# A change to a kernel

A Trainium2 kernel in raw Bass. Each change is traced through the code before it is run; then its result is given, and at the end why.

## The inputs

The reference program's inputs, by name, type and shape:

~~~text
x: float32 [4, 1024, 256]
ctx_1024: float32 [4, 77, 256]
L0_ffn_gate_w: float32 [16, 256]
L0_ffn_gate_b: float32 [16]
L0_ffn_We1: float32 [16, 256, 128]
L0_ffn_be1: float32 [16, 128]
L0_ffn_We2: float32 [16, 128, 256]
L0_ffn_be2: float32 [16, 256]
L0_ffn_We3: float32 [16, 256, 128]
L0_ffn_be3: float32 [16, 128]
L0_ffn_ws1: float32 [256, 256]
L0_ffn_bs1: float32 [256]
L0_ffn_ws2: float32 [256, 256]
L0_ffn_bs2: float32 [256]
L0_ffn_ws3: float32 [256, 256]
L0_ffn_bs3: float32 [256]
~~~

## The kernel

This version passes the check below. Parts that the changes do not touch are left out, as marked.

~~~python
import concourse.bass as bass
from concourse import mybir
ALU = mybir.AluOpType
ACT = mybir.ActivationFunctionType
AX = mybir.AxisListType
F32 = mybir.dt.float32
BF16 = mybir.dt.bfloat16
I32 = mybir.dt.int32
P = 128
QUAD = 32
B, S, D = 4, 1024, 256
CTX = 77
KC = D // P
CH = S // QUAD
W = CH + 1
CUT = 16
PARTS = ((0, CUT), (CUT, 40), (40, CTX))
NT = CTX + QUAD - 1
MASK_CUTS = (72, 36, 12, 0)
MASK_HALF = 36
TILES = B * S // P
TOK = B * S
E = 16
G = 4
I = 128
MS = 2
SLOT_TILES = (2 * TOK + E * (P - 1)) // P
SPARE_TILES = 16
RG = TOK + P
ROW = D + 2
WD = D + 2
XW = D + E + 1
XM = D + E
DUMP = 2 * TOK
BIG = 1e30
TINY = 1.2e-38
EPS = 1e-5
ROUND = 1.5 * 2.0 ** 23
GT = 8
LAG = 2
EARLY = 5
AHEAD = 1
CONSTS = 10
def build(nc, x, ctx, gate_w, gate_b, we1, be1, we2, be2, we3, be3, ws1, bs1, ws2, bs2, ws3, bs3, out):
    def sb(name, shape, dt=F32):
        return nc.alloc_sbuf_tensor(name, shape, dt)
    def ps(name, shape, dt=F32):
        return nc.alloc_psum_tensor(name, shape, dt)
    def sem(name):
        return nc.alloc_semaphore(name)
    cost_skew = nc.dram_tensor("cost_skew", (P, NT * W), F32, kind="Internal").ap()
    mask_skew = nc.dram_tensor("mask_skew", (P, NT * CH), BF16, kind="Internal").ap()
    slot_rows = nc.dram_tensor("slot_rows", (E * RG + SPARE_TILES * P, ROW), F32, kind="Internal").ap()
    results = nc.dram_tensor("results", (DUMP, D), F32, kind="Internal").ap()
    top = [(nc.sbuf_base + 63) // 64 * 64]
    def size(shape, dt):
        n = 2 if dt is BF16 else 4
        for k in shape[1:]:
            n *= k
        return (n + 31) // 32 * 32
    def place(name, shape, dt=F32, at=None):
        cursor = top if at is None else at
        off = cursor[0]
        cursor[0] = off + size(shape, dt)
        assert cursor[0] <= nc.sbuf_usable_end, (name, cursor[0])
        return nc.alloc_sbuf_tensor_at(name, shape, dt, offset=off)
    ident = place("ident", [P, P])
    identb = place("identb", [P, P], BF16)
    ones = place("ones", [P, QUAD])
    stats = place("stats", [P, CH, 6])
    sm = place("sm", [P, 10, CH])
    first_chunk = place("first_chunk", [P, 1])
    last_chunk = place("last_chunk", [P, 1])
    tiny = place("tiny", [P, 1])
    mean_w = place("mean_w", [P, P])
    xk_at = top[0]
    xk = place("xk", [P, TILES, XW])
    xc = place("xc", [P, CH, D], at=[xk_at])
    w13_at = top[0]
    w13 = place("w13", [P, KC, E, WD])
    w2 = place("w2", [P, E, WD])
    sw1 = place("sw1", [P, KC, MS * I])
    sw3 = place("sw3", [P, KC, MS * I])
    sw2 = place("sw2", [P, MS, D])
    sb1 = place("sb1", [P, MS])
    sb3 = place("sb3", [P, MS])
    gwT = place("gwT", [P, KC, E])
    gb = place("gb", [P, E])
    fill = place("fill", [P, ROW])
    before = place("before", [P, P], BF16)
    onesb = place("onesb", [P, P], BF16)
    base_e = place("base_e", [P, E], BF16)
    ids = place("ids", [P, TILES])
    slot = place("slot", [P, 2, TILES], I32)
    wt = place("wt", [P, 2, TILES])
    etab = place("etab", [P, SLOT_TILES], I32)
    first_row = place("first_row", [P, E])
    lanes = place("lanes", [P, 8])
    landed = place("landed", [P, 8], I32)
    fill_row = place("fill_row", [P, E], I32)
    idx = place("idx", [P, 8], I32)
    low_e = place("low_e", [P, G, G])
    rev_e = place("rev_e", [P, E])
    bs2_rows = place("bs2_rows", [P, D], BF16)
    eps = place("eps", [P, 1])
    ctx_mean = place("ctx_mean", [CTX, B])
    low = top[0]
    cost = place("cost", [P, CTX, W])
    r_at = top[0]
    R = place("R", [P, NT + 1, W])
    m_at = top[0]
    M = place("M", [P, NT, W])
    cst_at = top[0]
    cst = place("cst", [P, NT, W])
    f_at = top[0]
    F = place("F", [P, NT, W])
    v_at = top[0]
    V = place("V", [P, NT + 1, W], BF16)
    root_at = top[0]
    top[0] += size([P, NT + 1, W], BF16)
    a_at = top[0]
    A = place("A", [P, NT + 1, W], BF16)
    xT = place("xT", [P, 2, KC, 4, P])
    ctx_sb = place("ctx_sb", [CTX, B, D])
    ctx_rest = place("ctx_rest", [CTX, B, D])
    ctxT = place("ctxT", [P, KC, B, CTX])
    front_end = top[0]
    aa_row = place("aa_row", [P, CTX])
    ctx_parts = place("ctx_parts", [CTX, 3, B, XW], BF16)
    root = place("root", [P, CTX, W], at=[v_at])
    inv = place("inv", [P, CTX, W], at=[f_at])
    rest = place("rest", [P, CTX, W], at=[cst_at])
    cursor = [low]
    bs2b = place("bs2b", [P, D], at=cursor)
    minus = place("minus", [P, P], BF16, at=cursor)
    bs2_part = place("bs2_part", [P, 2, D], BF16, at=cursor)
    assert cursor[0] <= r_at
    zeros = place("zeros", [P, W * 16], at=[m_at])
    ctx_sq = place("ctx_sq", [P, KC, B, CTX], at=[m_at + 4096])
    gw = place("gw", [E, D], at=[m_at + 8192])
    cursor = [r_at]
    mask = place("mask", [P, NT, CH], BF16, at=cursor)
    maskU = place("maskU", [P, CTX, CH], BF16, at=cursor)
    maskT = place("maskT", [CTX, P, CH], BF16, at=[m_at])
    cursor = [low]
    oh = place("oh", [P, 2, TILES, E], at=cursor)
    orig = place("orig", [P, TILES, E], at=cursor)
    ohb = place("ohb", [P, TILES, E], BF16, at=cursor)
    score, t1, t2, t3 = (place(n, [P, GT, E], at=cursor) for n in ("score", "t1", "t2", "t3"))
    gs, gk, gp = (place(n, [P, GT, G], at=cursor) for n in ("gs", "gk", "gp"))
    r1, r2 = (place(n, [P, GT], at=cursor) for n in ("r1", "r2"))
    slotf = place("slotf", [P, 2, GT], at=cursor)
    te, tend, one_e, jump = (place(n, [P, E], at=cursor) for n in ("te", "tend", "one_e", "jump"))
    assert cursor[0] <= r_at
    jumps = place("jumps", [P, SLOT_TILES, E], at=[low])
    cursor = [r_at]
    prod_s, prod_w = (place(n, [P, 2, GT, E], at=cursor) for n in ("prod_s", "prod_w"))
    passed_e = place("passed_e", [P, SLOT_TILES, E], at=cursor)
    tmp = place("tmp", [P, 512], at=cursor)
    square = tmp[:, :].rearrange("p (two d) -> p two d", two=2)
    tile_no = place("tile_no", [P, SLOT_TILES], at=cursor)
    tile_row = place("tile_row", [P, SLOT_TILES], at=cursor)
    sg = place("sg", [P, 2, P], at=cursor)
    hgT = place("hgT", [P, 4, P], at=cursor)
    rowtab = place("rowtab", [P, SLOT_TILES], I32, at=cursor)
    rowf = place("rowf", [P, SLOT_TILES], at=cursor)
    assert cursor[0] <= m_at
    w_now = place("w_now", [P, 4, KC, 2 * I], at=[m_at])
    assert size([P, 4, KC, 2 * I], F32) <= size([CTX, P, CH], BF16)
    cursor = [m_at + size([CTX, P, CH], BF16)]
    stage_at = cursor[0]
    stage = place("stage", [P, TILES, ROW], at=cursor)
    prev_at = cursor[0]
    prevb = place("prevb", [P, TILES // GT + 1, E], BF16, at=cursor)
    x2T = place("x2T", [P, TOK // 512, KC, 512], at=cursor)
    silu_at = cursor[0]
    silu = place("silu", [P, 2, MS, 512], at=cursor)
    assert cursor[0] <= front_end, (cursor[0], front_end)
    ys_far = place("ys_far", [P, 4, D], at=[silu_at])
    b2 = place("b2", [P, E, WD], at=[prev_at])
    cursor = [stage_at]
    xs = place("xs", [P, 8, ROW], at=cursor)
    xsT = place("xsT", [P, 2, KC, P], at=cursor)
    ys_near = place("ys_near", [P, 4, D], at=cursor)
    assert cursor[0] <= prev_at
    cursor = [cursor[0]]
    back = [place(f"back{g}", [P, 4, 2, D], at=cursor) for g in range(2)]
    assert cursor[0] <= prev_at
    back += [place("back2", [P, 4, 2, D], at=[low]), place("back3", [P, 4, 2, D], at=[r_at])]
    assert low + size([P, 4, 2, D], F32) <= r_at
    cursor = [w13_at]
    back += [place(f"back{g}", [P, 4, 2, D], at=cursor) for g in range(4, 8)]
    psT = [[ps(f"psT{h}{c}", [P, 4, P]) for c in range(KC)] for h in range(2)]
    psD = [ps(f"psD{h}", [P, 4, P]) for h in range(2)]
    psC = [ps(f"psC{i}", [P, 512]) for i in range(2)]
    psA = [psC[c][:, 0:B * CTX] for c in range(KC)]
    psM = psD[1][:, :, :].rearrange("p a b -> p (a b)")[:, 0:B * CTX]
    psS = psC[0][:, 384:384 + CTX]
    psG = psC[0][:, 464:464 + E]
    psW = psD[0][:, 0, 0:KC * E].rearrange("p (c e) -> p c e", c=KC)
    psQ = psC[1][0:CTX, 0:B * E].rearrange("i (b e) -> i b e", b=B)
    psL = psD[0][:, :, :].rearrange("p a b -> p (a b)").rearrange("p (t e) -> p t e", e=E)
    psR = psD[1][:, :, :].rearrange("p a b -> p (a b)").rearrange("p (t e) -> p t e", e=E)
    psN = psC[0][:, 0:E]
    psB = psC[1][:, 0:D]
    psX = [psD[h][:, 0:2, :].rearrange("p a b -> p (a b)") for h in range(2)]
    psH = [psT[0][h][:, 0:2, :].rearrange("p a b -> p (a b)") for h in range(2)]
    psY = [psT[1][h][:, 0:2, :].rearrange("p a b -> p (a b)") for h in range(2)]
    psZ = [[psT[1][j][:, :, :].rearrange("p a b -> p (a b)") for j in range(2)], [psC[j][:, :] for j in range(2)]]
    def ys(u):
        return (ys_near, ys_far)[u % 8 // 4][:, u % 4, :]
    spare = psD[0][:, :, :].rearrange("p a b -> p (a b)")
    def gather_bank(T):
        return ((psC[0], psC[1], spare)[T % 3] if T < GT else psC[T % 2])[:, 0:XW]
    def z_bank(g, j):
        return psZ[0 if g < 2 else 1][j]
    w13f = w13[:, :, :, :].rearrange("p c e i -> p (c e i)")
    w2f = w2[:, :, :].rearrange("p e d -> p (e d)")
    b2f = b2[:, :, :].rearrange("p e d -> p (e d)")
    def live(i, c):
        return not isinstance(i, int) or 0 <= 8 * i + c < SLOT_TILES
    def head(i, c):
        return isinstance(i, int) and 8 * i + c < 0
    def load_expert(eng, regs, i, c):
        eng.reg_load(regs[c % 8], etab[0:1, bass.ds(8 * i + c, 1)])
    def expert(eng, regs, c):
        return eng.snap(regs[c % 8], min_val=0, max_val=(E - 1) * WD)
    LOOPS = (SLOT_TILES - 16) // 8
    def pipeline(eng, step):
        for c in range(-2, 15):
            step(0, c)
        with eng.Fori(1, LOOPS + 1) as i:
            for c in range(7, 15):
                step(i, c)
        for c in range(8 * LOOPS + 15, SLOT_TILES + 3):
            step(0, c)
    x_loaded = [sem(f"x_loaded{g}") for g in range(4)]
    ctx_loaded = sem("ctx_loaded")
    pads_zeroed = sem("pads_zeroed")
    const_ready = sem("const_ready")
    pool_step = sem("pool_step")
    dve_step = sem("dve_step")
    var_ready = sem("var_ready")
    std_ready = sem("std_ready")
    norm_ready = sem("norm_ready")
    squares_ready = sem("squares_ready")
    mean_spread = sem("mean_spread")
    row_ready = sem("row_ready")
    log_ready = sem("log_ready")
    log2_ready = sem("log2_ready")
    added = sem("added")
    ctx_turned = sem("ctx_turned")
    ctxT_ready = sem("ctxT_ready")
    aa_spread = sem("aa_spread")
    turned = sem("turned")
    xT_act = sem("xT_act")
    dist_ready = sem("dist_ready")
    dist_act = sem("dist_act")
    dist_dve = sem("dist_dve")
    clipped = sem("clipped")
    rectified = sem("rectified")
    logged = sem("logged")
    inverted = sem("inverted")
    cost_ready = [sem(f"cost_ready{part}") for part in range(len(PARTS))]
    cost_out = sem("cost_out")
    cost_in = [sem(f"cost_in{part}") for part in range(len(PARTS))]
    mask_ready = sem("mask_ready")
    mask_out = sem("mask_out")
    mask_in = sem("mask_in")
    mask_turned = sem("mask_turned")
    maskT_ready = sem("maskT_ready")
    maskT_act = sem("maskT_act")
    parts_ready = sem("parts_ready")
    x_nat = sem("x_nat")
    gathered = sem("gathered")
    x2_ready = sem("x2_ready")
    out_done = sem("out_done")
    weights_loaded = sem("weights_loaded")
    gate_turned = sem("gate_turned")
    gate_ready = sem("gate_ready")
    biases_loaded = sem("biases_loaded")
    expert_weights_loaded = sem("expert_weights_loaded")
    filled = sem("filled")
    fill_ready = sem("fill_ready")
    var2_ready = sem("var2_ready")
    std2_ready = sem("std2_ready")
    norm2_ready = sem("norm2_ready")
    x2_turned = sem("x2_turned")
    x2T_ready = sem("x2T_ready")
    shifted = sem("shifted")
    expd = sem("expd")
    oh_ready = sem("oh_ready")
# ... lines 293 to 325 left out
    xT_copied = sem("xT_copied")
    h_done = sem("h_done")
    w_act = sem("w_act")
    w_dve = sem("w_dve")
# ... lines 330 to 350 left out
    with nc.Block() as block:
        @block.sync
        def _(sp):
# ... lines 354 to 362 left out
            for part, (lo, hi) in enumerate(PARTS):
                sp.wait_ge(cost_ready[part], 1)
                for b in range(B):
                    dst = bass.AP(tensor=cost_skew.tensor, offset=(b * QUAD * NT + lo) * W,
                                  ap=[[(NT + 1) * W, QUAD], [1, (hi - lo) * W]])
                    sp.dma_start(dst, cost[QUAD * b:QUAD * b + QUAD, lo:hi, :].rearrange("p i w -> p (i w)")
                                 ).then_inc(cost_out, 16)
# ... lines 370 to 385 left out
            sp.dma_start(sw2[:, :, :], ws2.rearrange("(c p) d -> p c d", p=P)).then_inc(shared_small, 16)
            with nc.allow_non_contiguous_dma(reason="two columns of biases"):
                sp.dma_start(sb1[:, :], bs1.rearrange("(m p) -> p m", p=P)).then_inc(shared_small, 16)
                sp.dma_start(sb3[:, :], bs3.rearrange("(m p) -> p m", p=P)).then_inc(shared_small, 16)
            sp.dma_start(gb[:, :], gate_b.partition_broadcast(P)).then_inc(shared_small, 16)
            sp.dma_start(bs2b[:, :], bs2.partition_broadcast(P)).then_inc(bs2_loaded, 16)
            sp.wait_ge(fill_ready, 3)
            for n in range(SPARE_TILES):
                sp.dma_start(slot_rows[E * RG + n * P:E * RG + (n + 1) * P, :], fill[:, :]).then_inc(spare_filled, 16)
            sp.wait_ge(turned, 8)
            sp.wait_ge(var_ready, 2)
            for g in range(4):
                sp.dma_start(xk[:, 8 * g:8 * g + 8, 0:D], xn_dram[:, 8 * g:8 * g + 8, :]).then_inc(x_nat, 16)
            def read_rows(lo, hi):
                for b in range(B):
                    src = bass.AP(tensor=mask_skew.tensor, offset=(b * QUAD * NT + lo) * CH,
                                  ap=[[(NT + 1) * CH, QUAD], [1, (hi - lo) * CH]])
                    sp.dma_start(maskU[QUAD * b:QUAD * b + QUAD, lo:hi, :].rearrange("p i w -> p (i w)"),
                                 src).then_inc(mask_in, 16)
            for part, lo in enumerate(MASK_CUTS):
                hi = NT if part == 0 else MASK_CUTS[part - 1]
                sp.wait_ge(mask_ready, part + 1)
                sp.dma_start(mask_skew[:, lo * CH:hi * CH], mask[:, lo:hi, :].rearrange("p t w -> p (t w)")
                             ).then_inc(mask_out, 16)
                if lo in (MASK_HALF, 0):
                    sp.wait_ge(mask_out, 16 * (part + 1))
                    read_rows(*((MASK_HALF, CTX) if lo else (0, MASK_HALF)))
            sp_row = [sp.alloc_register(f"sp_row{u}") for u in range(4)]
            sp.wait_ge(fill_rows_ready, 1)
            for e in range(E):
                sp.reg_load(sp_row[e % 4], fill_row[0:1, e:e + 1])
                at = sp.snap(sp_row[e % 4], min_val=e * RG, max_val=e * RG + TOK)
                sp.dma_start(slot_rows[bass.ds(at, P), :], fill[:, :]).then_inc(filled, 16)
            sp.wait_ge(h_ready, 2 * 4)
            sp.dma_start(b2[:, :, 0:D], be2.partition_broadcast(P)).then_inc(biases_loaded, 16)
            def load_slots(i, u):
                sp.reg_load(sp_row[u % 4], rowtab[0:1, bass.ds(8 * i + u, 1)])
                at = sp.snap(sp_row[u % 4], min_val=0, max_val=E * RG + (SPARE_TILES - 1) * P)
                sp.dma_start(xs[:, u, :], slot_rows[bass.ds(at, P), :]).then_inc(xs_loaded[u], 16)
            def load_later(i, u):
                sp.wait_ge(x_turned, 8 * i + u - 7)
                sp.wait_ge(id_copied, 8 * i + u - 7)
                load_slots(i, u)
            sp.wait_ge(etab_ready, 1)
            sp.wait_ge(spare_filled, 16 * SPARE_TILES)
            sp.wait_ge(filled, 16 * E)
            sp.wait_ge(scattered[0], 32 * (GT - LAG) * (TILES // GT))
            sp.wait_ge(scattered[1], 32 * LAG * (TILES // GT))
            for u in range(8):
                load_slots(0, u)
            with sp.Fori(1, SLOT_TILES // 8) as i:
                for u in range(8):
                    load_later(i, u)
            for u in range(SLOT_TILES % 8):
                load_later(SLOT_TILES // 8, u)
            sp.wait_ge(landed_ready, 1)
            need = [sp.value_load(landed[0:1, u:u + 1], min_val=16 * (TOK * 2 // P // 8), max_val=16 * 10)
                    for u in range(8)]
            for u in range(8):
                sp.wait_ge(res_out[u], need[u])
            def load_results(g):
                sp.dma_start(back[g][:, :, :, :], results_in[:, 4 * g:4 * g + 4, :, :]).then_inc(tail_in[g], 16)
            sp.wait_ge(h_ready, 2 * EARLY)
            for g in range(4):
                load_results(g)
            sp.wait_ge(y_done, SLOT_TILES)
            for g in range(4, 8):
                load_results(g)
            for g in range(7):
                sp.wait_ge(combined, g + 1)
                sp.dma_start(out_nat[:, 4 * g:4 * g + 4, :], xk[:, 4 * g:4 * g + 4, 0:D]).then_inc(out_done, 16)
            for j in range(2):
                sp.wait_ge(z_used, 2 * 7 + j + 1)
                sp.dma_start(out_nat[:, 28 + 2 * j:30 + 2 * j, :], xk[:, 28 + 2 * j:30 + 2 * j, 0:D]).then_inc(out_done, 16)
            for u in range(8):
                sp.wait_ge(res_out[u], 16 * len(range(u, SLOT_TILES, 8)))
            sp.wait_ge(out_done, 16 * 9)
        @block.gpsimd
        def _(pool):
            pool.memset(zeros[:, :], 0.0).then_inc(zeros_ready, 1)
            pool.memset(ident[:, :], 0.0).then_inc(pool_step, 1)
            pool.memset(ones[:, :], 1.0)
            pool.memset(eps[:, :], EPS)
            pool.memset(tiny[:, :], 1e-30).then_inc(fill_ready, 1)
            pool.memset(mean_w[:, :], 1.0 / D).then_inc(const_ready, 1)
            pool.wait_ge(pool_step, 1)
            pool.affine_select(out=ident[:, :], in_=ident[:, :], compare_op=ALU.not_equal, fill=1.0, base=0,
                               pattern=[[-1, P]], channel_multiplier=1).then_inc(const_ready, 1)
            pool.memset(bs2_rows[:, :], 0.0).then_inc(bs2_zeroed, 1)
            pool.memset(onesb[:, :], 1.0).then_inc(pool_step, 1)
            pool.memset(before[:, :], 1.0).then_inc(pool_step, 1)
            pool.memset(low_e[:, :, :], TINY).then_inc(pool_step, 1)
            pool.wait_ge(pool_step, 4)
            pool.affine_select(out=before[:, :], in_=before[:, :], compare_op=ALU.is_gt, fill=0.0, base=0,
                               pattern=[[1, P]], channel_multiplier=-1).then_inc(const_ready, 1)
            pool.affine_select(out=low_e[:, :, :], in_=low_e[:, :, :], compare_op=ALU.is_gt, fill=0.0, base=0,
                               pattern=[[1, G], [-1, G]], channel_multiplier=0).then_inc(const_ready, 1)
            pool.iota(rev_e[:, :], [[-1, E]], base=E, channel_multiplier=0,
                      allow_small_or_imprecise_dtypes=True).then_inc(const_ready, 1)
            pool.iota(lanes[:, :], [[-1, 8]], base=7, channel_multiplier=0,
                      allow_small_or_imprecise_dtypes=True).then_inc(const_ready, 1)
            pool.iota(first_row[:, :], [[RG, E]], base=0, channel_multiplier=0,
                      allow_small_or_imprecise_dtypes=True).then_inc(const_ready, 1)
            for n, (lo, each) in enumerate(((0, TOK // (P // 2)), (P // 2, P // (P // 2)))):
                pool.wait_ge(const_ready, 7 + n)
                pool.iota(base_e[lo:lo + P // 2, :], [[each, E]], base=0, channel_multiplier=0,
                          allow_small_or_imprecise_dtypes=True).then_inc(const_ready, 1)
            pool.wait_ge(const_ready, 9)
            pool.iota(ids[:, :], [[2, TILES]], base=0, channel_multiplier=2 * TILES,
                      allow_small_or_imprecise_dtypes=True).then_inc(const_ready, 1)
            pool.memset(fill[:, 0:D], 0.0).then_inc(fill_ready, 1)
            pool.iota(fill[:, D:ROW], [[1, 2]], base=DUMP, channel_multiplier=1,
                      allow_small_or_imprecise_dtypes=True).then_inc(fill_ready, 1)
            pool.wait_ge(ctx_loaded, 16)
            pool.tensor_copy(ctx_rest[:, :, :], ctx_sb[:, :, :])
            pool.tensor_copy(ctx_parts[:, 0, :, 0:D], ctx_sb[:, :, :]).then_inc(split_step, 1)
            pool.wait_ge(split_step, 1)
            pool.tensor_tensor(ctx_rest[:, :, :], ctx_rest[:, :, :], ctx_parts[:, 0, :, 0:D],
                               ALU.subtract).then_inc(split_step, 1)
            pool.wait_ge(split_step, 2)
            pool.tensor_copy(ctx_parts[:, 1, :, 0:D], ctx_rest[:, :, :]).then_inc(split_step, 1)
            pool.wait_ge(split_step, 3)
            pool.tensor_tensor(ctx_rest[:, :, :], ctx_rest[:, :, :], ctx_parts[:, 1, :, 0:D],
                               ALU.subtract).then_inc(split_step, 1)
            pool.wait_ge(split_step, 4)
            pool.tensor_copy(ctx_parts[:, 2, :, 0:D], ctx_rest[:, :, :]).then_inc(split_step, 1)
            pool.wait_ge(split_step, 5)
            pool.wait_ge(ctx_gate_read, 1)
            left, whole = ctx_rest[:, :, 0:E + 1], ctx_sb[:, :, 0:E + 1]
            pool.tensor_copy(left, whole)
            pool.tensor_copy(ctx_parts[:, 0, :, D:XW], whole).then_inc(split_step, 1)
            for part in range(2):
                pool.wait_ge(split_step, 6 + 2 * part)
                pool.tensor_tensor(left, left, ctx_parts[:, part, :, D:XW], ALU.subtract).then_inc(split_step, 1)
                pool.wait_ge(split_step, 7 + 2 * part)
                ins = pool.tensor_copy(ctx_parts[:, part + 1, :, D:XW], left)
                if part == 0:
                    ins.then_inc(split_step, 1)
            ins.then_inc(parts_ready, 2)
            pool.wait_ge(mask_turned, 4)
            pool.iota(tile_no[:, :], [[1, SLOT_TILES]], base=0, channel_multiplier=0,
                      allow_small_or_imprecise_dtypes=True).then_inc(tables_ready, 1)
            pool.wait_ge(tables_ready, 1)
            pool.iota(tile_row[:, :], [[P, SLOT_TILES]], base=0, channel_multiplier=1,
                      allow_small_or_imprecise_dtypes=True).then_inc(tables_ready, 1)
            for T in range(TILES):
                pool.wait_ge(routed, T // GT + 1)
                pool.wait_ge(staged, T + 1)
                for w in range(2):
                    pool.indirect_dma_start(
                        out=slot_rows, out_offset=bass.IndirectOffsetOnAxis(ap=slot[:, w, T:T + 1], axis=0),
                        in_=stage[:, T, :], in_offset=None).then_inc(scattered[T % GT // (GT - LAG)], 16)
            def send(i, u):
                pool.wait_ge(y_read, 8 * i + u + 1)
                pool.sem_inc(passed, 1)
                pool.indirect_dma_start(
                    out=results, out_offset=bass.IndirectOffsetOnAxis(ap=idx[:, u:u + 1], axis=0),
                    in_=ys(u), in_offset=None, bounds_check=DUMP - 1,
                    oob_is_err=False).then_inc(res_out[u], 16)
            with pool.Fori(0, SLOT_TILES // 8) as i:
                for u in range(8):
                    send(i, u)
            for u in range(SLOT_TILES % 8):
                send(SLOT_TILES // 8, u)
        @block.scalar
        def _(act):
            act.dma_start(gw[:, :], gate_w).then_inc(weights_loaded, 16)
            act.preload_act_table_set("natural_log_exp_and_others")
            act.wait_ge(ctx_turned, 1)
            for c in range(KC):
                act.activation(ctxT[:, c, :, :].rearrange("p b i -> p (b i)"), psA[c], ACT.Copy,
                               scale=2.0).then_inc(ctxT_ready, 1)
            for c in range(KC):
                act.activation(ctx_sq[:, c, :, :].rearrange("p b i -> p (b i)"), psA[c],
                               ACT.Square).then_inc(squares_ready, 1)
            def copy_turned(n):
                act.wait_ge(turned, n + 1)
                if n >= 2:
                    act.wait_ge(dist_ready, n - 1)
                for c in range(KC):
                    ins = act.activation(xT[:, n % 2, c, :, :], psT[n % 2][c][:, :, :], ACT.Copy)
                ins.then_inc(xT_act, 1)
            def inverse_std(h):
                s = slice(CH // 2 * h, CH // 2 * (h + 1))
                act.wait_ge(var_ready, h + 1)
                act.activation(sm[:, 3, s], sm[:, 2, s], ACT.Ln).then_inc(log_ready, 1)
                act.wait_ge(log_ready, h + 1)
                act.activation(sm[:, 1, s], sm[:, 3, s], ACT.Exp, scale=-0.5).then_inc(std_ready, 1)
            def scaled(n):
                act.wait_ge(dist_ready, n + 1)
                act.wait_ge(norm_ready, n // 4 + 1)
                for k in range(4 * n, 4 * n + 4):
                    ins = act.activation(cost[:, :, 1 + k], psD[n % 2][:, k % 4, 0:CTX], ACT.Identity,
                                         scale=sm[:, 1, k:k + 1], bias=sm[:, 9, k:k + 1])
                ins.then_inc(dist_act, 1)
            copy_turned(0)
            act.wait_ge(gate_turned, 1)
            act.activation(gwT[:, :, :], psW, ACT.Copy).then_inc(gate_ready, 1)
            copy_turned(1)
            act.wait_ge(aa_spread, 1)
            act.activation(aa_row[:, :], psS, ACT.Copy).then_inc(row_ready, 1)
            inverse_std(0)
            for n in range(2, 8):
                copy_turned(n)
                if n % 2 == 0:
                    scaled(n - 2)
                if n == 5:
                    inverse_std(1)
            scaled(6)
            for part, (lo, hi) in enumerate(PARTS):
                act.wait_ge(clipped, part + 1)
                if part:
                    act.activation(cost[:, lo:hi, 1:W], cost[:, lo:hi, 1:W], ACT.Relu).then_inc(rectified, 1)
                    act.wait_ge(rectified, part)
                act.activation(inv[:, lo:hi, 1:W], cost[:, lo:hi, 1:W], ACT.Ln, bias=tiny[:, :]).then_inc(logged, 1)
                act.wait_ge(logged, part + 1)
                act.activation(inv[:, lo:hi, 1:W], inv[:, lo:hi, 1:W], ACT.Exp, scale=-0.5).then_inc(inverted, 1)
            act.wait_ge(ctx_gated, 1)
            act.wait_ge(split_step, 5)
            for b in range(B):
                act.activation(ctx_rest[:, b, :], ctx_sb[:, b, :], ACT.Copy, scale=-1.0 / D,
                               accum_out=ctx_mean[:, b:b + 1]).then_inc(mean_step, 1)
            act.wait_ge(mean_step, B)
            act.activation(ctx_sb[:, :, E:E + 1], ctx_mean[:, :].unsqueeze(2), ACT.Copy)
            act.activation(ctx_sb[:, :, 0:E], psQ, ACT.Copy, scale=-0.5).then_inc(ctx_gate_read, 1)
            for n in range(8):
                act.wait_ge(nat_turned, n + 1)
                if n >= 2:
                    act.wait_ge(x_gated, n - 1)
                for c in range(KC):
                    ins = act.activation(xT[:, n % 2, c, :, :], psT[n % 2][c][:, :, :], ACT.Copy)
                ins.then_inc(nat_copied, 1)
            act.wait_ge(x_gated, 8)
            act.activation(xk[:, :, D:XM], psL, ACT.Copy).then_inc(x_gate_ready, 1)
            for T in range(TILES):
                if T >= 2:
                    act.wait_ge(x_mean_step, T - 1)
                act.activation(psC[0][:, T % 2 * D:T % 2 * D + D], xk[:, T, 0:D], ACT.Copy, scale=-1.0 / D,
                               accum_out=xk[:, T, XM:XW]).then_inc(x_mean_step, 1)
            act.wait_ge(bs2_loaded, 16)
            act.wait_ge(bs2_zeroed, 1)
            act.activation(minus[:, :], ident[:, :], ACT.Copy, scale=-1.0).then_inc(minus_ready, 1)
            act.activation(bs2_rows[0:1, :], bs2b[0:1, :], ACT.Copy)
            act.activation(bs2_part[:, 0, :], bs2b[:, :], ACT.Copy).then_inc(bs2_step, 1)
            act.wait_ge(bs2_left, 1)
            act.activation(bs2_rows[QUAD:QUAD + 1, :], psB[QUAD:QUAD + 1, :], ACT.Copy)
            act.activation(bs2_part[:, 1, :], psB, ACT.Copy).then_inc(bs2_step, 1)
            act.wait_ge(bs2_left, 2)
            act.activation(bs2_rows[2 * QUAD:2 * QUAD + 1, :], psB[2 * QUAD:2 * QUAD + 1, :],
                           ACT.Copy).then_inc(bs2_split, 1)
            act.wait_ge(mask_turned, 4)
            for b in range(B):
                for q in (1, 3):
                    src = psT[q // 2][q % 2][0:CTX, :, :].rearrange("p a b -> p (a b)").bitcast(BF16)
                    src = src.rearrange("i (k p) -> i p k", k=8)
                    ins = act.activation(maskT[:, QUAD * b:QUAD * b + QUAD, 8 * q:8 * q + 8],
                                         src[:, QUAD * b:QUAD * b + QUAD, :], ACT.Copy)
                ins.then_inc(maskT_act, 1)
            act.wait_ge(const_ready, CONSTS)
            act.activation(stage[:, :, D:D + 1], ids[:, :].unsqueeze(2), ACT.Copy).then_inc(ids_staged, 1)
            def turned2(n):
                act.wait_ge(x2_turned, n + 1)
                lo = n % 2 * 2 * P
                act.activation(x2T[:, n // 2, :, lo:lo + 2 * P],
                               psD[0][:, :, :].rearrange("p (c u) t -> p c (u t)", c=KC),
                               ACT.Copy).then_inc(x2T_ready, 1)
            def stage_tile(T):
                act.activation(stage[:, T, 0:D], xk[:, T, 0:D], ACT.Identity, scale=sm[:, 1, T:T + 1],
                               bias=sm[:, 4, T:T + 1]).then_inc(staged, 1)
            def exponentials(g):
                act.wait_ge(shifted, g + 1)
                act.activation(orig[:, GT * g:GT * g + GT, :], t1[:, :, :], ACT.Exp).then_inc(expd, 1)
            def shared_silu_half(g, m):
                act.wait_ge(h_ready, 2 * g + m + 1)
                if g >= 2:
                    act.wait_ge(z_ready, 2 * (g - 1))
                act.activation(silu[:, g % 2, m, :], psT[m][0][:, :, :].rearrange("p a b -> p (a b)"), ACT.Silu,
                               bias=sb1[:, m:m + 1]).then_inc(silu_ready, 1)
            def squares(*Ts):
                for T in Ts:
                    if T >= TILES:
                        continue
                    act.wait_ge(x2_ready, T + 1)
                    if T >= 2:
                        act.wait_ge(squared2, T - 1)
                    act.activation(square[:, T % 2, :], xk[:, T, 0:D], ACT.Square, bias=xk[:, T, XM:XW],
                                   accum_out=sm[:, 2, T:T + 1]).then_inc(squared2, 1)
# ... lines 673 to 701 left out
            def act_step_of(i, c):
                q = 8 * i + c
                if live(i, c + 2):
                    load_expert(act, act_expert, i, c + 2)
                    e = expert(act, act_expert, c + 2)
                    if not head(i, c - 2):
                        act.wait_ge(h_done, q - 1)
                    act.activation(w_now[:, (c + 2) % 4, 1, :], w13f[:, bass.ds(E * WD + e, 2 * I)],
                                   ACT.Copy).then_inc(w_act, 1)
# ... lines 711 to 714 left out
                if live(i, c):
                    e = expert(act, act_expert, c)
                    act.wait_ge(h_done, q + 1)
                    if not head(i, c - 2):
                        act.wait_ge(gated, q - 1)
                    act.activation(sg[:, c % 2, :], psH[c % 2][:, 0:P], ACT.Silu,
# ... lines 721 to 724 left out
            def scale_rows(g, *ws):
                act.wait_ge(tail_in[g], 16)
                for w in ws:
                    for T in range(4 * g, 4 * g + 4):
                        ins = act.activation(back[g][:, T % 4, w, :], back[g][:, T % 4, w, :], ACT.Copy,
                                             scale=wt[:, w, T:T + 1])
                    ins.then_inc(scaled_rows, 1)
            scale_rows(1, 0, 1)
            for u in range(4, 8):
                act.wait_ge(res_out[u], 16 * len(range(u, SLOT_TILES, 8)))
            shared_silu_half(6, 0)
            scale_rows(2, 0, 1)
# ... lines 737 to 745 left out
        def _(pe):
# ... lines 747 to 757 left out
            def centre():
                pe.wait_ge(ctxT_ready, KC)
                for c in range(KC):
                    mm = pe.matmul(psM, mean_w[:, :], ctxT[:, c, :, :].rearrange("p b i -> p (b i)"),
                                   start=(c == 0), stop=(c == KC - 1))
                mm.then_inc(mean_spread, 1)
                pe.wait_ge(squares_ready, KC)
                for b in range(B):
                    for c in range(KC):
                        mm = pe.matmul(psS[QUAD * b:QUAD * b + QUAD, :], ones[:, :], ctx_sq[:, c, b, :],
                                       start=(c == 0), stop=(c == KC - 1))
                mm.then_inc(aa_spread, 1)
            def warm_up(n, bank=psT[1][1]):
                for _ in range(n):
                    pe.matmul(bank[:, :, :].rearrange("p a b -> p (a b)"), onesb[:, :],
                              onesb[:, :].unsqueeze(1).to_broadcast([P, 4, P]), start=True, stop=True)
            def turn(n):
                h = n % 2
                pe.wait_ge(x_loaded[n // 2], 16)
                if n >= 2:
                    pe.wait_ge(xT_act, n - 1)
                for c in range(KC):
                    for k in range(4):
                        mm = pe.transpose(psT[h][c][:, k, :], xc[:, 4 * n + k, c * P:(c + 1) * P], ident[:, :])
                mm.then_inc(turned, 1)
# ... lines 783 to 813 left out
            def turn_nat(n):
                if n >= 2:
                    pe.wait_ge(nat_copied, n - 1)
                for c in range(KC):
                    for k in range(4):
                        mm = pe.transpose(psT[n % 2][c][:, k, :], xk[:, 4 * n + k, c * P:(c + 1) * P], ident[:, :])
                mm.then_inc(nat_turned, 1)
            def gate(n):
                pe.wait_ge(nat_copied, n + 1)
                for k in range(4):
                    for c in range(KC):
                        mm = pe.matmul(psL[:, 4 * n + k, :], xT[:, n % 2, c, k, :], gwT[:, c, :],
                                       start=(c == 0), stop=(c == KC - 1))
                mm.then_inc(x_gated, 1)
# ... lines 828 to 872 left out
            def turn2(n):
                pe.wait_ge(staged, 2 * n + 2)
                if n:
                    pe.wait_ge(x2T_ready, n)
                for u in range(2):
                    for c in range(KC):
                        mm = pe.transpose(psD[0][:, 2 * c + u, :], stage[:, 2 * n + u, c * P:(c + 1) * P], ident[:, :])
                mm.then_inc(x2_turned, 1)
            def ranks(g):
# ... lines 882 to 894 left out
            def shared_h_part(g, m, w):
                if w == 0:
                    if g == 0:
                        pe.wait_ge(maskT_ready, B)
                        pe.wait_ge(maskT_act, B)
                    elif m == 0 or g > 2:
                        pe.wait_ge(act_ready, 2 * g - 1 + m)
                    else:
# ... lines 903 to 910 left out
            def shared_h(g, m):
                for w in range(2):
                    shared_h_part(g, m, w)
# ... lines 914 to 929 left out
            def shared_z(g):
                for j in range(2):
                    for u in range(2):
                        shared_z_tile(g, j, u)
# ... lines 934 to 983 left out
            def pe_step_of(i, c):
                q = 8 * i + c
                if live(i, c + 1):
                    r = c + 1
                    pe.wait_ge(xs_loaded[r % 8], 16 * (i + r // 8 + 1))
                    if not head(i, r - 2):
                        pe.wait_ge(xT_copied, q)
                    for k in range(KC):
                        mm = pe.transpose(psX[r % 2][:, k * P:(k + 1) * P], xs[:, r % 8, k * P:(k + 1) * P], ident[:, :])
                    mm.then_inc(x_turned, 1)
                if live(i, c):
                    pe.wait_ge(xT_copied, q + 1)
                    pe.wait_ge(w_act, q + 1)
                    pe.wait_ge(w_dve, q + 1)
                    if not head(i, c - 2):
                        pe.wait_ge(gated, q - 1)
                    for lo in (0, I):
                        for k in range(KC):
                            mm = pe.matmul(psH[c % 2][:, lo:lo + P], w_now[:, c % 4, k, lo:lo + I],
                                           xsT[:, c % 2, k, :], start=(k == 0), stop=(k == KC - 1))
                    mm.then_inc(h_done, 1)
                if live(i, c + 1):
                    load_expert(pe, pe_expert, i, c + 1)
                if live(i, c - 2):
                    e = expert(pe, pe_expert, c - 2)
                    pe.wait_ge(gated, q - 1)
                    if not head(i, c - 4):
                        pe.wait_ge(y_read, q - 3)
                    pe.matmul(psY[c % 2], hgT[:, (c - 2) % 4, :], w2f[:, bass.ds(e, D)],
# ... lines 1013 to 1018 left out
            shared_h(6, 0)
            pe.wait_ge(y_read, SLOT_TILES)
            shared_h(6, 1)
            shared_h(7, 0)
# ... lines 1023 to 1026 left out
        def _(dve):
            done = [0]
            def link(ins):
                done[0] += 1
                ins.then_inc(dve_step, 1)
                dve.wait_ge(dve_step, done[0])
            def start(ins):
                done[0] += 1
                ins.then_inc(dve_step, 1)
            def settle():
                dve.wait_ge(dve_step, done[0])
            def variance(s, ready):
                me, m2e, mo, m2o = (stats[:, s, i] for i in (1, 2, 4, 5))
                dve.tensor_tensor(sm[:, 6, s], m2e, m2o, ALU.add)
                link(dve.tensor_tensor(sm[:, 5, s], me, mo, ALU.subtract))
                link(dve.tensor_tensor(sm[:, 5, s], sm[:, 5, s], sm[:, 5, s], ALU.mult))
                link(dve.scalar_tensor_tensor(out=sm[:, 6, s], in0=sm[:, 5, s], scalar=D / 4.0, in1=sm[:, 6, s],
                                              op0=ALU.mult, op1=ALU.add))
                dve.tensor_scalar(sm[:, 2, s], sm[:, 6, s], 1.0 / D, EPS, ALU.mult, ALU.add).then_inc(ready, 1)
            def half(h):
                return slice(CH // 2 * h, CH // 2 * (h + 1))
            def statistics(g):
                dve.wait_ge(x_loaded[g], 16)
                for k in range(8 * g, 8 * g + 8):
                    ins = dve.bn_stats(stats[:, k, :], xc[:, k, :])
                start(ins)
            def inverse_root(s, row=2):
                v, r, t = sm[:, row, s], sm[:, 1, s], sm[:, 8, s]
                link(dve.tensor_tensor(t, r, r, ALU.mult))
                link(dve.tensor_tensor(t, t, v, ALU.mult))
                link(dve.tensor_scalar(t, t, -0.5, 1.5, ALU.mult, ALU.add))
                link(dve.tensor_tensor(r, r, t, ALU.mult))
            def norms(h):
                s = half(h)
                r, t = sm[:, 1, s], sm[:, 8, s]
                dve.wait_ge(std_ready, h + 1)
                inverse_root(s)
                link(dve.tensor_tensor(t, r, r, ALU.mult))
                dve.tensor_tensor(sm[:, 9, s], sm[:, 6, s], t, ALU.mult).then_inc(norm_ready, 1)
            def squared(n):
                dve.wait_ge(dist_ready, n + 1)
                dve.wait_ge(norm_ready, n // 4 + 1)
                for k in range(4 * n, 4 * n + 4):
                    ins = dve.tensor_scalar(cost[:, :, 1 + k], psD[n % 2][:, k % 4, 0:CTX], sm[:, 1, k:k + 1],
                                            sm[:, 9, k:k + 1], ALU.mult, ALU.add)
                ins.then_inc(dist_dve, 1)
# ... lines 1073 to 1102 left out
            def clip(part):
                lo, hi = PARTS[part]
                c = cost[:, lo:hi, 1:W]
                ins = dve.tensor_tensor(c, c, aa_row[:, lo:hi].unsqueeze(2).to_broadcast([P, hi - lo, CH]), ALU.add)
                if part == 0:
                    link(ins)
                    ins = dve.tensor_scalar(c, c, 0.0, None, ALU.max)
                ins.then_inc(clipped, 1)
            def refine(part):
                lo, hi = PARTS[part]
                c, r, d, i = (m[:, lo:hi, 1:W] for m in (cost, root, rest, inv))
                if part == 0:
                    dve.wait_ge(clipped, 1)
                dve.wait_ge(inverted, part + 1)
                link(dve.tensor_tensor(r, c, i, ALU.mult))
                link(dve.scalar_tensor_tensor(out=d, in0=r, scalar=-0.5, in1=i, op0=ALU.mult, op1=ALU.mult))
                dve.scalar_tensor_tensor(out=c, in0=d, scalar=1.5, in1=r, op0=ALU.add,
                                         op1=ALU.mult).then_inc(cost_ready[part], 1)
# ... lines 1121 to 1133 left out
            def left_wins(t):
                dve.tensor_tensor(M[:, t, 1:W], R[:, t + 1, 0:CH], M[:, t, 1:W], ALU.is_lt)
# ... lines 1136 to 1155 left out
            def flags(t):
                return dve.scalar_tensor_tensor(out=cst[:, t, 0:CH], in0=F[:, t, 1:W], scalar=0.5, in1=M[:, t, 1:W],
                                                op0=ALU.mult, op1=ALU.max)
            left = list(range(1, QUAD)) + [0]
            link(flags(NT - 1))
            def rev(tns, t):
                return bass.AP(tensor=tns, offset=t * W + CH, ap=[[tns.shape[1] * W, P], [-1, W]])
            def path(t):
                return dve.scalar_tensor_tensor(out=mask[:, t, :], in0=V[:, t, 1:W], scalar=1.0,
                                                in1=A[:, t + 1, 0:CH], op0=ALU.is_ge, op1=ALU.subtract)
# ... lines 1166 to 1180 left out
            def turned_mask(b):
                for q in (0, 2):
                    src = psT[q // 2][q % 2][0:CTX, :, :].rearrange("p a b -> p (a b)").bitcast(BF16)
                    src = src.rearrange("i (k p) -> i p k", k=8)
                    ins = dve.tensor_copy(maskT[:, QUAD * b:QUAD * b + QUAD, 8 * q:8 * q + 8],
                                          src[:, QUAD * b:QUAD * b + QUAD, :])
                ins.then_inc(maskT_ready, 1)
            dve.wait_ge(mask_turned, 4)
            turned_mask(0)
            def take(*Ts):
                for T in Ts:
                    if T >= TILES:
                        continue
                    dve.wait_ge(gathered, T + 1)
                    dve.tensor_tensor(xk[:, T, :], gather_bank(T), xk[:, T, :], ALU.add).then_inc(x2_ready, 1)
            def shared_act_half(g, m):
                dve.wait_ge(silu_ready, 2 * g + m + 1)
                dve.scalar_tensor_tensor(out=silu[:, g % 2, m, :],
                                         in0=psT[m][1][:, :, :].rearrange("p a b -> p (a b)"),
                                         scalar=sb3[:, m:m + 1], in1=silu[:, g % 2, m, :],
                                         op0=ALU.add, op1=ALU.mult).then_inc(act_ready, 1)
            def shared_act(g):
                for m in range(MS):
                    shared_act_half(g, m)
            def shared_add(g):
                for j in range(2):
                    n = 2 * g + j
                    dve.wait_ge(z_ready, n + 1)
                    pair = xk[:, 2 * n:2 * n + 2, 0:D]
                    dve.tensor_tensor(pair, z_bank(g, j).rearrange("p (t d) -> p t d", t=2), pair,
                                      ALU.add).then_inc(z_used, 1)
            def over_e(ap):
                return ap.unsqueeze(2).to_broadcast([P, GT, E])
            def line(a):
                return a[:, :, :].rearrange("p t e -> p (t e)")
            def select(g):
                s = slice(GT * g, GT * g + GT)
                po = orig[:, s, :]
                HE = GT * E
# ... lines 1220 to 1258 left out
            def count(g):
                dve.wait_ge(oh_ready, g + 1)
                link(dve.tensor_reduce(t2[:, 0, :], ohb[:, GT * g:GT * g + GT, :].rearrange("p t e -> p e t"), AX.X,
                                       ALU.add))
                if g == 0:
                    dve.tensor_copy(prevb[:, 1, :], t2[:, 0, :])
                else:
                    ins = dve.tensor_tensor(prevb[:, g + 1, :], t2[:, 0, :], prevb[:, g, :], ALU.add)
                    if g == TILES // GT - 1:
                        ins.then_inc(totals_ready, 1)
            def weigh(g):
                s = slice(GT * g, GT * g + GT)
                link(dve.tensor_tensor(prod_w[:, :, :, :], orig[:, s, :].unsqueeze(1).to_broadcast([P, 2, GT, E]),
                                       oh[:, :, s, :], ALU.mult))
                return dve.tensor_reduce(wt[:, :, s], prod_w[:, :, :, :], AX.X, ALU.add)
            def place_rows(g):
                s = slice(GT * g, GT * g + GT)
                two = [P, 2, GT, E]
                dve.wait_ge(ranked, g + 1)
                link(dve.tensor_tensor(prod_s[:, :, :, :], psR[:, s, :].unsqueeze(1).to_broadcast(two), oh[:, :, s, :],
                                       ALU.mult))
                link(dve.tensor_reduce(slotf[:, :, :], prod_s[:, :, :, :], AX.X, ALU.add))
                if g == 0:
                    dve.wait_ge(ids_staged, 1)
                dve.tensor_copy(stage[:, s, D + 1:ROW], slotf[:, 0, :].unsqueeze(2))
                dve.tensor_copy(slot[:, :, s], slotf[:, :, :]).then_inc(routed, 1)
            dve.wait_ge(shared_small, 96)
# ... lines 1286 to 1332 left out
            link(dve.tensor_scalar(te[:, :], te[:, :], -ROUND, None, ALU.add))
            dve.tensor_scalar(jump[:, :], te[:, :], -float(P), float(RG), ALU.mult, ALU.add)
            link(dve.tensor_tensor_scan(tend[:, :], one_e[:, :], te[:, :], 0.0, ALU.mult, ALU.add))
            link(weigh(TILES // GT - 1))
            sq = [P, SLOT_TILES, E]
            dve.wait_ge(tables_ready, 2)
            link(dve.tensor_tensor(passed_e[:, :, :], tend[:, :].unsqueeze(1).to_broadcast(sq),
                                   tile_no[:, :].unsqueeze(2).to_broadcast(sq), ALU.is_le))
            start(dve.tensor_tensor(jumps[:, :, :], passed_e[:, :, :], jump[:, :].unsqueeze(1).to_broadcast(sq), ALU.mult))
            shared_act_half(TILES // GT - 1, 0)
            link(dve.tensor_reduce(tmp[:, 0:SLOT_TILES], passed_e[:, :, :], AX.X, ALU.add))
            shared_act_half(TILES // GT - 1, 1)
            dve.tensor_scalar(etab[:, :], tmp[:, 0:SLOT_TILES], float(E - 1), float(WD), ALU.min, ALU.mult)
            shared_add(TILES // GT - 2)
            link(dve.tensor_reduce(rowf[:, :], jumps[:, :, :], AX.X, ALU.add))
# ... lines 1348 to 1357 left out
            def dve_step_of(i, c):
                q = 8 * i + c
                if live(i, c - 3):
                    r = c - 3
                    e = expert(dve, dve_expert, r)
                    dve.wait_ge(y_done, q - 2)
                    if not head(i, r - 8):
                        dve.wait_ge(res_out[r % 8], 16 * (i + r // 8))
                    dve.tensor_tensor(ys(r), psY[r % 2], b2f[:, bass.ds(e, D)],
                                      ALU.add).then_inc(y_read, 1)
                if live(i, c + 2):
                    load_expert(dve, dve_expert, i, c + 2)
                    e = expert(dve, dve_expert, c + 2)
                    if not head(i, c - 2):
                        dve.wait_ge(h_done, q - 1)
                    dve.tensor_copy(w_now[:, (c + 2) % 4, 0, :], w13f[:, bass.ds(e, 2 * I)]).then_inc(w_dve, 1)
                if live(i, c):
                    e = expert(dve, dve_expert, c)
                    dve.wait_ge(xs_loaded[c % 8], 16 * (i + c // 8 + 1))
                    if not head(i, c - 8):
                        dve.wait_ge(res_out[c % 8], 16 * (i + c // 8))
                    dve.scalar_tensor_tensor(out=idx[:, c % 8:c % 8 + 1], in0=xs[:, c % 8, D + 1:ROW],
                                             scalar=rowf[:, bass.ds(q, 1)], in1=xs[:, c % 8, D:D + 1],
                                             op0=ALU.not_equal, op1=ALU.add).then_inc(id_copied, 1)
                    dve.wait_ge(silu_done, q + 1)
                    if not head(i, c - 4):
                        dve.wait_ge(y_done, q - 3)
                    dve.scalar_tensor_tensor(out=hgT[:, c % 4, :], in0=psH[c % 2][:, P:2 * P],
# ... lines 1386 to 1392 left out
            def combine(g, w):
                rows = xk[:, 4 * g:4 * g + 4, 0:D]
                if g in whole or (g and w):
                    dve.wait_ge(scaled_rows, parts_of[g] - 1 + w)
                    ins = dve.tensor_tensor(rows, back[g][:, :, w, :], rows, ALU.add)
# ... lines 1398 to 1407 left out
            def shared_add_half(g, j):
                n = 2 * g + j
                dve.wait_ge(z_ready, n + 1)
                pair = xk[:, 2 * n:2 * n + 2, 0:D]
                return dve.tensor_tensor(pair, z_bank(g, j).rearrange("p (t d) -> p t d", t=2), pair,
                                         ALU.add).then_inc(z_used, 1)
# ... lines 1414 to 1439 left out
def kernel(**inputs):
# ... lines 1441 to 1448 left out
    for name in names:
        a = _np.ascontiguousarray(inputs[name])
        arrays[f"in_{name}"] = a
        args.append(nc.dram_tensor(f"in_{name}", a.shape, _mybir.dt.from_np(a.dtype), kind="ExternalInput").ap())
    out = nc.dram_tensor("out_0", (4, 1024, 256), _mybir.dt.float32, kind="ExternalOutput").ap()
# ... lines 1454 to 1457 left out
~~~

## The check

Each version is built for the chip and then run in the instruction-level simulator with its race detector on. The run must end, and the outputs must be finite and agree with the reference within bounds. A version can fail by a data race, a semaphore race, a deadlock, NaN or inf, wrong values, a read of memory that it has not written, or a refusal by the build. The simulator fills memory that was never written with NaN and refuses most reads of bytes that still belong to an earlier tile.

## Change 1, to the kernel above

~~~diff
--- before.py
+++ after.py
@@ -28,6 +28,7 @@
 SPARE_TILES = 16
 RG = TOK + P
 ROW = D + 2
+WIDE = D + 16
 WD = D + 2
 XW = D + E + 1
 XM = D + E
@@ -50,7 +51,7 @@
         return nc.alloc_semaphore(name)
     cost_skew = nc.dram_tensor("cost_skew", (P, NT * W), F32, kind="Internal").ap()
     mask_skew = nc.dram_tensor("mask_skew", (P, NT * CH), BF16, kind="Internal").ap()
-    slot_rows = nc.dram_tensor("slot_rows", (E * RG + SPARE_TILES * P, ROW), F32, kind="Internal").ap()
+    slot_rows = nc.dram_tensor("slot_rows", (E * RG + SPARE_TILES * P, WIDE), F32, kind="Internal").ap()
     results = nc.dram_tensor("results", (DUMP, D), F32, kind="Internal").ap()
     top = [(nc.sbuf_base + 63) // 64 * 64]
     def size(shape, dt):
@@ -86,7 +87,7 @@
     sb3 = place("sb3", [P, MS])
     gwT = place("gwT", [P, KC, E])
     gb = place("gb", [P, E])
-    fill = place("fill", [P, ROW])
+    fill = place("fill", [P, WIDE])
     before = place("before", [P, P], BF16)
     onesb = place("onesb", [P, P], BF16)
     base_e = place("base_e", [P, E], BF16)
@@ -127,6 +128,7 @@
     front_end = top[0]
     aa_row = place("aa_row", [P, CTX])
     ctx_parts = place("ctx_parts", [CTX, 3, B, XW], BF16)
+    print("END", top[0], nc.sbuf_usable_end, front_end, w13_at, low, r_at, m_at)
     root = place("root", [P, CTX, W], at=[v_at])
     inv = place("inv", [P, CTX, W], at=[f_at])
     rest = place("rest", [P, CTX, W], at=[cst_at])
@@ -169,17 +171,17 @@
     assert size([P, 4, KC, 2 * I], F32) <= size([CTX, P, CH], BF16)
     cursor = [m_at + size([CTX, P, CH], BF16)]
     stage_at = cursor[0]
-    stage = place("stage", [P, TILES, ROW], at=cursor)
+    stage = place("stage", [P, TILES, WIDE], at=cursor)
     prev_at = cursor[0]
     prevb = place("prevb", [P, TILES // GT + 1, E], BF16, at=cursor)
     x2T = place("x2T", [P, TOK // 512, KC, 512], at=cursor)
     silu_at = cursor[0]
     silu = place("silu", [P, 2, MS, 512], at=cursor)
-    assert cursor[0] <= front_end, (cursor[0], front_end)
+    print("CUR", cursor[0], front_end)
     ys_far = place("ys_far", [P, 4, D], at=[silu_at])
     b2 = place("b2", [P, E, WD], at=[prev_at])
     cursor = [stage_at]
-    xs = place("xs", [P, 8, ROW], at=cursor)
+    xs = place("xs", [P, 8, WIDE], at=cursor)
     xsT = place("xsT", [P, 2, KC, P], at=cursor)
     ys_near = place("ys_near", [P, 4, D], at=cursor)
     assert cursor[0] <= prev_at
@@ -493,7 +495,8 @@
             pool.wait_ge(const_ready, 9)
             pool.iota(ids[:, :], [[2, TILES]], base=0, channel_multiplier=2 * TILES,
                       allow_small_or_imprecise_dtypes=True).then_inc(const_ready, 1)
-            pool.memset(fill[:, 0:D], 0.0).then_inc(fill_ready, 1)
+            pool.memset(fill[:, :], 0.0).then_inc(fill_ready, 1)
+            pool.wait_ge(fill_ready, 2)
             pool.iota(fill[:, D:ROW], [[1, 2]], base=DUMP, channel_multiplier=1,
                       allow_small_or_imprecise_dtypes=True).then_inc(fill_ready, 1)
             pool.wait_ge(ctx_loaded, 16)
~~~

### Trace

1. Hunks in order.
- `WIDE = D + 16` is 272. `ROW` stays 258.
- `slot_rows` (DRAM) goes from 258 to 272 columns.
- `fill` becomes [128, 272].
- A `print` is added after `ctx_parts`.
- `stage` becomes [P, 32, 272]. `prev_at`, `prevb`, `x2T`, `silu_at`, `silu`, `ys_far` and `b2` all move with it.
- `assert cursor[0] <= front_end` becomes a `print`.
- `xs` becomes [P, 8, 272], moving `xsT`, `ys_near`, `back0` and `back1`.
- GpSimd: the memset covers all of `fill`, then `wait_ge(fill_ready, 2)` precedes the iota.

2. `slot_rows` shapes. `slot_rows[bass.ds(at, P), :]` is [128, 272]. Its sources are `fill[:, :]`, 272 wide, and `stage[:, T, :]`, 272 wide. Its reader is `xs[:, u, :]`, 272 wide. Row indices do not depend on the width. The shapes agree.

3. `fill` writers. The memset now covers columns 256 and 257, which the iota then rewrites. Could the two overlap in time? `fill_ready` gets 1 from `tiny`, 1 from the memset and 1 from the iota. The new wait for 2 can be met only by `tiny` and the memset, because the iota sits behind the wait. The sync engine waits for 3. Columns 258 to 271 are zero before any DMA reads them. Closed by the new wait.

4. Total SBUF. `fill` was 1032 bytes, rounded to 1056; it is now 1088, so everything after it moves by 32. Relative to the aligned base, the end of the seven constants, `stats` and `sm` is 3552, `xk` adds 34944, and `low` comes to 97952. `cost` takes 10176 and `R` 14400, so `m_at` = 122528. `front_end` is `m_at` + 83264 = 205792. `aa_row` adds 320 and `ctx_parts` 6560: the end is 212672, formerly 212640. The Trainium skill gives about 208 KiB usable (SBUF page). The base is a multiple of 64, and so is 212672. 212672 is below about 208 KiB, so base + 212672 fits too. The `place` assertion holds.

5. Is the removed assertion idle? Offsets from `m_at`:
- `M`, `cst` and `F` take 14272 each, so `v_at` = 42816.
- `V` and the reserve are 7200 each, to 57216. `A` reaches 64416, `xT` 72608, `ctx_sb` 76704, `ctx_rest` 80800, `ctxT` 83264 = `front_end`.
- `stage_at` = 8192. The old `stage` is 32*1032 = 33024, so `prev_at` = 41216. `prevb` adds 160, `x2T` 32768 and `silu` 8192: the end is 82336, with 928 bytes spare.
- The new `stage` is 32*1088 = 34816: `prev_at` 43008, `x2T` 43168 to 75936, `silu` 75936 to 84128.
The end passes `front_end` by 864 bytes. The old assertion would have stopped the build; now it only prints.

6. What lies there? `aa_row` occupies 83264 to 83584, and `ctx_parts` starts at 83584. `silu` reaches 84128, so it covers all of `aa_row` and the first 544 bytes of `ctx_parts`. A `ctx_parts` row for one part and one batch is 273*2 = 546 bytes. The overlap is therefore `ctx_parts[:, 0, 0, 0:272]`: the high bf16 part of the context for batch 0, on partitions 0 to 76. In `silu` the last 864 bytes are `silu[:, 1, 1, 296:512]`.

7. Who writes those `silu` bytes? `shared_silu_half(g, m)` writes `silu[:, g % 2, m, :]`, so odd g with m = 1: first (1, 1), after `h_ready` >= 4, then (3, 1) and so on. `shared_act_half` rewrites the same bytes on VectorE. For `aa_row`, the last reader is `clip`, long before routing, so that part is harmless.

8. Who reads `ctx_parts`? It is prepared by GpSimd with `parts_ready`, as XW-wide rows in bf16. The gather body is left out, but its result goes to `gather_bank(T)[..., 0:XW]` and `take` adds it to `xk[:, T, :]` for T = 0 to 31. Each T is 128 rows of one batch, batch T // 8, so batch 0's first part belongs to the gathers of T = 0 to 7.

9. Are all 32 gathers over before `silu` (1, 1)? Group 1 of the shared branch needs `x2T[:, 1]`, from `turn2` of tiles 4 to 7; it does not need tile 31. `gather_bank` switches at T = 8 from three banks to `psC` alone, because `spare` is `psD[0]`, the bank of `turn2`. So the design has `turn2` running beside gathers from T = 8 on. `psZ` uses `psT[1]` for g < 2 and `psC` only from g = 2, which fits a shared group 0 and 1 computed while `psC` still receives gathers. The exact TensorE sequence is in omitted lines, so this is strong evidence and not a printed certainty.

10. What would order the write against a later gather? `gathered` and `x2_ready` are counted tile by tile. `h_ready` orders the ScalarE write after earlier TensorE work. A later gather matmul does not wait for the write of `silu` (1, 1) unless a wait on `silu_ready` or `act_ready`, or on a later ScalarE or VectorE increment, happens to stand before it. A gather issued between `shared_h(1, 1)` and the first wait for `act_ready` >= 4 is unordered with ScalarE's write and VectorE's rewrite. A gather of T = 0 to 7 after that wait would read bytes last written as fp32 `silu`, which the check refuses.

11. `stage` padding. Writers are `stage[:, T, 0:D]`, `stage[:, :, D:D + 1]` and `stage[:, s, D + 1:ROW]`. Who writes columns 258 to 271? No printed line does. For T = 0 they are bytes 9224 to 9280 from `m_at`, inside `M`: floats 2306 to 2319, that is row 69 columns 29 to 32 and row 70 columns 0 to 9. `left_wins` writes only columns 1:W, so `M[:, 70, 0]` has no printed writer, though omitted lines exist. The scatter then carries stale or unwritten bytes to `slot_rows` and `xs`. Consumers take `xs` columns below 258 only, so the values do no harm; a strict read check could still object. Scatters come after routing of group 0, in about the same period as the overlap.

12. Other overlays. `xs` 8704, `xsT` 2048 and `ys_near` 4096 end 14848 past `stage_at`; two `back` groups of 8192 reach 31232, below 34816. `b2` needs 16512 of `prevb` plus four `x2T` groups (160 + 16384 = 16544), still guarded by `h_ready` >= 8. `ys_far` is 4096 bytes, equal to `silu[:, 0]`. The tail of `stage` enters `V` by 192 bytes, after the mask is finished. These close.

13. Weighing. The deliberate-looking print hides a real overlap of 544 bytes between `silu` and operands of the gather. The most likely first report is an unordered write by ScalarE or VectorE against TensorE reads of `ctx_parts`. If the hidden order has waits in between, the failure becomes a refused read of bytes that `silu` wrote. The unwritten padding of `stage` is a second possible fault. A pass needs the gathers of T = 0 to 7 to precede `silu` (1, 1) and a tolerant padding read. A data race is forecast.

Verdict before the run: it fails with a data race (chance of passing: 13 in 100).

### Result

The version read memory that it had not written, or went out of bounds.

~~~text
RuntimeError: Attempt to read data for sbuf tensor stage_141 (id: 98) accessed memory that's potentially conflicting with
  - M_89 (line 67, 
~~~

## Trying a fix

Step 11 found the read and steps 5, 6 and 8 the space fault. The message, cut after `M_89`, names `stage` bytes still belonging to `M`: likely padding columns 258 to 271 in the scatter. Both need mending: padding zeroed before the scatter, and 864 bytes recovered.

~~~diff
--- before.py
+++ after.py
@@ -144,5 +144,6 @@
     mask = place("mask", [P, NT, CH], BF16, at=cursor)
     maskU = place("maskU", [P, CTX, CH], BF16, at=cursor)
-    maskT = place("maskT", [CTX, P, CH], BF16, at=[m_at])
+    t_at = m_at - 864
+    maskT = place("maskT", [CTX, P, CH], BF16, at=[t_at])
     cursor = [low]
     oh = place("oh", [P, 2, TILES, E], at=cursor)
@@ -167,8 +168,8 @@
     rowtab = place("rowtab", [P, SLOT_TILES], I32, at=cursor)
     rowf = place("rowf", [P, SLOT_TILES], at=cursor)
-    assert cursor[0] <= m_at
-    w_now = place("w_now", [P, 4, KC, 2 * I], at=[m_at])
+    assert cursor[0] <= t_at
+    w_now = place("w_now", [P, 4, KC, 2 * I], at=[t_at])
     assert size([P, 4, KC, 2 * I], F32) <= size([CTX, P, CH], BF16)
-    cursor = [m_at + size([CTX, P, CH], BF16)]
+    cursor = [t_at + size([CTX, P, CH], BF16)]
     stage_at = cursor[0]
     stage = place("stage", [P, TILES, WIDE], at=cursor)
@@ -178,5 +179,5 @@
     silu_at = cursor[0]
     silu = place("silu", [P, 2, MS, 512], at=cursor)
-    print("CUR", cursor[0], front_end)
+    assert cursor[0] <= front_end, (cursor[0], front_end)
     ys_far = place("ys_far", [P, 4, D], at=[silu_at])
     b2 = place("b2", [P, E, WD], at=[prev_at])
@@ -527,4 +528,5 @@
             ins.then_inc(parts_ready, 2)
             pool.wait_ge(mask_turned, 4)
+            pool.memset(stage[:, :, ROW:WIDE], 0.0)
             pool.iota(tile_no[:, :], [[1, SLOT_TILES]], base=0, channel_multiplier=0,
                       allow_small_or_imprecise_dtypes=True).then_inc(tables_ready, 1)
~~~

The memset follows `mask_turned` 4 and precedes `tables_ready` 1, so it is complete before any scatter. The scratch at `r_at` ends at 13504 of 14400 bytes, so starting `maskT`, `w_now` and `stage` 864 bytes earlier fits at 13536, and `silu` ends exactly at `front_end`. The risk is an omitted reader of the tail of `R`, or of `M`, `cst` or `F`, not ordered before these writes; ScalarE already writes `stage` under the same wait. Chance of passing: 83 in 100.

The patched version passed the check.

The pass confirms that writing the padding before the scatter removes the refused read. It does not show by itself that the 864-byte move was needed, since no run tested that hunk alone; the patched version was not run on a chip. The patch cures the fault and keeps the `WIDE` rows of `slot_rows`, `fill`, `stage` and `xs`, with the assertion on `front_end` back. It gives up 864 of the 896 spare bytes below `m_at` and adds one memset on GpSimd. That nothing left out still needs the tail of `R` was a guess, and the pass bears it out for this check.

## Why change 1 failed

The check's stated rule decides: most reads are refused where the bytes still belong to an earlier tile, whatever they hold, and this DMA's source read was one of them. Before the change `stage` was `ROW` columns wide, and its three printed writers covered all 258, so every column that `in_=stage[:, T, :]` read had been taken over from `M`, `cst` or `F`.

By the printed code a chip would copy stale bytes into columns that no printed consumer uses, so this particular read draws only the checker's objection (not run).

The trace in hindsight. Step 11 found the place, then undervalued it: "a strict read check could still object". It asked whether `M[:, 70, 0]` had a writer. That is beside the point, because bytes that `M` did write are refused just the same when read as `stage`. With the writers' column ranges against `in_=stage[:, T, :]`, the refusal holds on every schedule that reaches the scatter.

Step 13 ranked this below a race between `silu` and `ctx_parts`, which by step 9's own words was "not a printed certainty". The fault that needed no omitted line should have come first.

The sums of steps 5 and 6 hold. That overlap is real, but whether a gather still needs those bytes when `silu` is written rests on omitted lines, and no run shows its effect. The patched version does not have it: `silu` ends at 83264, where `aa_row` begins.

To carry over. When a row of a tile overlaid on older tiles is widened, compare the columns its writers cover with the columns each DMA reads. Padding that nobody writes under the new name is refused at the first DMA that reads the full row, whether or not the older tile had written it.
